# A change to a kernel

A Trainium2 kernel in raw Bass. Each change is traced through the code before it is run; then its result is given, and at the end why.

## The inputs

From the reference program:

~~~python
kernel_name = 'mk_decoder_postln_d1_seqx_r8_b22e7a'
~~~

The reference program's inputs, by name, type and shape:

~~~text
x: float32 [8, 256, 128]
ctx_1024: float32 [8, 64, 128]
mask_1x1xSxS2_fk1: float32 [1, 1, 256, 64]
L0_attn_Wq: float32 [128, 128]
L0_attn_bq: float32 [128]
L0_attn_Wk: float32 [128, 128]
L0_attn_bk: float32 [128]
L0_attn_Wv: float32 [128, 128]
L0_attn_bv: float32 [128]
L0_xattn_wq_w: float32 [128, 128]
L0_xattn_wq_b: float32 [128]
L0_xattn_wk_w: float32 [128, 128]
L0_xattn_wk_b: float32 [128]
L0_xattn_wv_w: float32 [128, 128]
L0_xattn_wv_b: float32 [128]
L0_xattn_dense_w: float32 [128, 128]
L0_xattn_dense_b: float32 [128]
L0_ffn_W1: float32 [128, 512]
L0_ffn_b1: float32 [512]
L0_ffn_W2: float32 [512, 128]
L0_ffn_b2: float32 [128]
~~~

## The kernel

This version passes the check below. Parts that the changes do not touch are left out, as marked.

~~~python
from contextlib import ExitStack
import concourse.bass as bass
from concourse import mybir
F32 = mybir.dt.float32
F32R = mybir.dt.float32r
ALU = mybir.AluOpType
ACT = mybir.ActivationFunctionType
AX = mybir.AxisListType
P = 128
B, S, D = 8, 256, 128
SC = 64
H, HD = 16, 8
FF = 512
QT = S // P
QUADS, HQ = 4, 4
PAIRS = H // 2
FC = FF // P
STRIP = 32
CELL = 16
QROWS = HQ * HD
NROWS = 3 * QROWS
MROWS = 2 * HQ
EPS = 1e-5
MASK_SCALE = -1e9
KSCALE = HD ** -0.5
WQ = [("wq", D), ("wqs", D), ("bq", 1), ("bqs", 1)]
WK = [("wk", D), ("wks", D), ("bk", 1), ("bks", 1)]
ROPE = [("cos", S), ("sin", S)]
WV = [("wv", D), ("bv", D), ("ident", P), ("head_of_row", HQ)]
CROSS = [("wqx", D), ("wkx", D), ("wvx", D), ("bqx", 1), ("bkx", 1), ("bvx", D), ("mask", S), ("key_of_row", SC)]
FFN = [("dense", D), ("w1", FF), ("w2", FC * D), ("b1", FC), ("dense_b", D), ("b2", D)]
def columns(fields):
    at, n = {}, 0
    for name, width in fields:
# ... lines 35 to 42 stand in the diff
        "qkp.7 qkp.5 M00.0 M10.0 v.4 E01.0 M11.1 E11.0 M01.1 E10.0 M30.1 M31.1 E21.1 E20.1 M00.2 E30.1 M30.2 "
        "mT2.2 E21.2 M01.3 M11.3 E30.2 Xm1.0 M00.4 E10.3 M21.4 M10.4 M31.4 Y0.0 Y1.0 E11.4 E21.4 E30.4 M21.5 "
        "M01.6 E01.5 E00.5 E20.5 E10.5 E30.5 PV1.5 Xm0.2 Xm1.2 M31.7 M11.7 E30.6 PV0.6 M30.7 E01.7 M20.7 E11.7 "
        "w1b.0 mT3.7 Y0.3 E31.7 Xm0.5 qx.6 w1a.1 pvx.5 w1a.2 x2T.3 w2.2 Y0.6 dn.5 mxT.7 w2.4 dn.7 w1a.6 w2.6 ",
    "s1":
        "kp.1 v.7 qkp.6 M30.0 M31.0 M21.0 E00.0 M20.1 E31.0 E20.0 M21.1 E01.1 mT3.1 M10.2 E00.1 E31.1 M11.2 "
        "E01.2 M21.3 M30.3 E20.2 E00.2 E31.2 Xm0.0 E20.3 M11.4 M01.4 E11.3 E01.3 E31.3 E01.4 M01.5 M10.5 M00.5 "
        "E31.4 M20.5 E31.5 M11.6 M10.6 Xm1.1 Xm0.1 E11.5 PV0.5 Y1.1 E01.6 M01.7 M00.7 M10.7 Xm0.3 Y1.2 PV1.6 "
        "E10.7 E00.7 Xm1.4 E21.7 E20.7 PV0.7 Y1.4 Xm1.5 mxT.5 Y1.5 x1T.7 qx.7 Xm1.6 mxT.6 a2T.5 Y1.6 pxT.6 Y0.7 "
        "x2T.5 x2T.6 w1b.7 ",
    "s2":
        "qp.0 qkp.2 qkp.4 v.6 M01.0 M11.0 M20.0 M10.1 E21.0 M00.1 E30.0 E10.1 M01.2 M31.2 E11.1 M20.2 M21.2 "
        "M20.3 M00.3 E10.2 E11.2 M10.3 M31.3 E21.3 E00.3 M20.4 E30.3 M30.4 E00.4 E10.4 E20.4 M30.5 M31.5 M11.5 "
        "M00.6 M30.6 M21.6 E21.5 M31.6 M20.6 E11.6 Y0.1 E20.6 E10.6 E21.6 E00.6 Xm1.3 Y0.2 E31.6 M21.7 pvT.6 "
        "Xm0.4 E30.7 Y1.3 Y0.4 PV1.7 pvT.7 Y0.5 dn.4 Xm0.6 Xm1.7 Xm0.7 a2T.6 Y1.7 a2T.7 w1b.6 ",
    "b0":
        "kp.0 qp.1 v.0 qkp.3 mT0.0 v.2 mT2.0 mT3.0 kxp.0 mT0.1 PV1.0 mT0.2 x1T.0 PV1.1 mT1.2 pvT.1 mT2.3 PV1.2 "
        "mT0.3 mT1.3 mT3.3 qx.1 mT0.4 PV0.3 mT1.4 pvT.3 mT3.4 qx.2 pvx.0 mT3.5 pxT.0 PV0.4 x1T.3 a2T.0 pvT.4 "
        "mT1.6 mT0.6 x1T.4 pvT.5 pvx.1 mxT.2 pxT.1 mT1.7 a2T.1 dn.1 mT2.7 w2.0 a2T.2 dn.2 pvx.3 x1T.6 pvx.4 dn.3 "
        "pxT.4 x2T.2 a2T.4 w1b.2 w1b.3 x2T.4 w1a.4 w1b.4 w1a.5 w2.5 w2.7 ",
    "b1":
        "v.1 v.3 v.5 mT1.0 vxb.0 mT1.1 PV0.0 mT2.1 pvT.0 vxa.0 PV0.1 qx.0 mT3.2 PV0.2 x1T.1 pvT.2 mxT.0 PV1.3 "
        "mT2.4 x1T.2 mT0.5 PV1.4 mT1.5 mT2.5 qx.3 dn.0 mxT.1 mT2.6 qx.4 mT3.6 x2T.0 mT0.7 w1a.0 x1T.5 qx.5 pvx.2 "
        "mxT.3 pxT.2 mxT.4 x2T.1 pxT.3 a2T.3 w1b.1 w2.1 pxT.5 w1a.3 pvx.6 w2.3 dn.6 pvx.7 pxT.7 w1b.5 x2T.7 "
        "w1a.7 ",
# ... lines 68 to 71 left out
        for before, use in enumerate(uses.split()):
# ... lines 73 to 76 left out
def build(nc, x_d, xT_d, ctxT_d, wq_d, wk_d, rope_d, wv_d, cross_d, ffn_d, out_d):
    with ExitStack() as ctx:
        def sb(name, shape):
            return ctx.enter_context(nc.sbuf_tensor(name, shape, F32))
        def psum(name, shape):
            return ctx.enter_context(nc.psum_tensor(name, shape, F32))
        def sem(name):
            return ctx.enter_context(nc.semaphore(name))
        def sems(name, n):
            return [sem(f"{name}{j}") for j in range(n)]
        z_self = [nc.dram_tensor(f"z_self{b}", [8, P, S], F32, kind="Internal").ap() for b in range(2)]
        z_qx = [nc.dram_tensor(f"z_qx{b}", [3, P, S], F32, kind="Internal").ap() for b in range(B)]
        z_kx = nc.dram_tensor("z_kx", [3, P, B, SC], F32, kind="Internal").ap()
# ... lines 90 to 95 left out
        def const(name):
            for array, fields in ((wq_pack, WQ), (wk_pack, WK), (rope_pack, ROPE), (wv_pack, WV), (cross_pack, CROSS), (ffn_pack, FFN)):
                at = columns(fields)[0]
                if name in at:
                    return array[:, at[name][0]:at[name][0] + at[name][1]]
            raise KeyError(name)
        xT = sb("xT_sb", [P, B, S])
        x_res = xT[:].rearrange("p b (t d) -> p b t d", d=D)
        qk = sb("qk", [P, B - 2, 2, S])
        v_rows = sb("v_rows", [P, B, S])
# ... lines 106 to 111 left out
        k_diag = sb("k_diag", [P, 2, HQ, QUADS, S])
        v_ones = sb("v_ones", [P, 2, QT, H, 3 * CELL])
        max_parts = sb("max_parts", [P, 2, QUADS, QT, STRIP])
        probs = sb("probs", [P, QUADS, HQ, QT, S])
# ... lines 116 to 120 left out
        x1_bias = sb("x1_bias", [P, B, QT, D])
# ... lines 122 to 124 left out
        kx_diag = sb("kx_diag", [P, 2, QUADS, HQ, SC])
        vx_ones = sb("vx_ones", [P, B, PAIRS, STRIP])
        maxx_parts = sb("maxx_parts", [P, 2, QT * QUADS, STRIP])
        probsx = sb("probsx", [P, PAIRS, S])
        ctxT = probsx[:, 0:B * 2 * SC // S, :].rearrange("p a (b j c) -> p (a b) j c", j=2, c=SC)
        attvT = sb("attvT", [P, 2, S])
        kx = attvT[:].rearrange("p j (b c) -> p (j b) c", c=SC)
        recip2 = sb("recip2", [P, QT * H])
        att2 = sb("att2", [P, QT, D])
        att2T = sb("att2T", [P, S])
        sum2 = sb("sum2", [P, QT, D])
        x2 = sb("x2", [P, QT, D])
        x2_bias = sb("x2_bias", [P, 2, QT, D])
        x2T = sb("x2T", [P, S])
        hT = sb("hT", [P, FC, S])
# ... lines 140 to 149 stand in the diff
        mask_hi = x2[:].rearrange("p t d -> p (t d)")
        key_of_row = sb("key_of_row", [P, 2 * SC])
        scores = psum("scores", [P, 3, 1024])
        bank = psum("bank", [P, 2, 512])
        written = {space: sem(f"written_{space}") for space in SPACES}
        read = {space: sem(f"read_{space}") for space in SPACES}
        def made(use, b):
            space, before = TURN[use, b]
            return written[space], before + 1
        def taken(use, b):
            space, before = TURN[use, b]
            return read[space], before + 1
# ... lines 162 to 164 left out
        def misc(use, b):
            at = SPACES.index(TURN[use, b][0])
            return scores[:, at, 0:512] if at < 3 else bank[:, at - 3, :]
        def score(use, b):
            return scores[:, SPACES.index(TURN[use, b][0]), :]
        y_zeroed = sem("y_zeroed")
        wq_in, wk_in, rope_in, wv_in, cross_in, ffn_in, ctxT_in = (
            sem(n) for n in ("wq_in", "wk_in", "rope_in", "wv_in", "cross_in", "ffn_in", "ctxT_in"))
        diag_zeroed, rows_zeroed, qx_zeroed = sems("diag_zeroed", 2), sem("rows_zeroed"), sem("qx_zeroed")
        v_cleared, vx_cleared, ones_placed, kx_cleared = sem("v_cleared"), sem("vx_cleared"), sem("ones_placed"), sem("kx_cleared")
        mask_step, consts_ready = sem("mask_step"), sem("consts_ready")
        xT_in, xres_in = sems("xT_in", 3), sem("xres_in")
        qk_swap_in = sem("qk_swap_in")
        first_terms, first_sum, first_hi, first_lo = (sems(n, 2) for n in ("first_terms", "first_sum", "first_hi", "first_lo"))
        first_low_out = sems("first_low_out", 2)
        rope_cos, rope_sin, rope_done = sem("rope_cos"), sem("rope_sin"), sem("rope_done")
        qk_hi_done, qk_lo_done = sem("qk_hi_done"), sem("qk_lo_done")
        z_hi_out, z_lo_out, q_in, k_in = sems("z_hi_out", 2), sem("z_lo_out"), sems("q_in", 2), sems("k_in", 2)
        diag_ready, kx_heads_in, v_placed = sems("diag_ready", 2), sems("kx_heads_in", 2), sems("v_placed", 2)
        max_hi_done, max_split = sems("max_hi_done", QUADS), sems("max_split", QUADS)
        recip1_done, sum1_done = sem("recip1_done"), sem("sum1_done")
        stats_done, aggr_done, rstd_done = (sems(n, 3) for n in ("stats_done", "aggr_done", "rstd_done"))
        eps_placed = sem("eps_placed")
        x1_done, x1b_done, qx_hi_done, qx_lo_done = sem("x1_done"), sem("x1b_done"), sem("qx_hi_done"), sem("qx_lo_done")
# ... lines 189 to 195 stand in the diff
            def load_wq():
                sp.dma_start(wq_pack[:], wq_d).then_inc(wq_in, 16)
            def load_wk():
                sp.dma_start(wk_pack[:], wk_d).then_inc(wk_in, 16)
            def load_rope():
                sp.dma_start(rope_pack[:], rope_d).then_inc(rope_in, 16)
            def load_cross():
                sp.dma_start(cross_pack[:], cross_d).then_inc(cross_in, 16)
            def load_ffn():
                sp.dma_start(ffn_pack[:], ffn_d).then_inc(ffn_in, 16)
            def load_ctxT():
                sp.dma_start(ctxT, ctxT_d).then_inc(ctxT_in, 16)
            def load_xT(b):
                sp.dma_start(xT[:, b, :], xT_d[:, b, :]).then_inc(xT_in[b], 16)
            def load_other_xT():
                sp.dma_start(xT[:, 2:B, :], xT_d[:, 2:B, :]).then_inc(xT_in[2], 16)
# ... lines 212 to 253 left out
            def load_k(b):
                rows_free(b, 1)
                k_image = z_self[b % 2][3:6].rearrange("s (r h g) c -> (s r) h g c", h=HQ, g=QUADS)
                if b < 2:
                    sp.wait_ge(diag_zeroed[b], 1)
                for h in range(HQ):
                    sp.dma_start(k_diag[h:NROWS:HQ, b % 2, h, :, :], k_image[:, h, :, :]).then_inc(k_in[b % 2], 16)
            def load_first_k():
                rows_free(0, 1)
                k_image = z_self[0][3:6].rearrange("s (r h g) c -> (s r) h g c", h=HQ, g=QUADS)
                sp.wait_ge(diag_zeroed[0], 1)
                for h in range(2):
                    sp.dma_start(k_diag[h:NROWS:HQ, 0, h, :, :], k_image[:, h, :, :]).then_inc(k_in[0], 16)
            def other_diag_heads():
# ... lines 268 to 274 stand in the diff
                sp.dma_start(kx_diag[rows, 1, :, :, :], kx_diag[rows, 0, :, :, :]).then_inc(kx_heads_in[1], 16)
            def load_x():
                for b in range(B):
                    for use in ("qp", "kp", "v") if b < 2 else ("qkp", "v"):
                        sp.wait_ge(*made(use, b))
                sp.dma_start(x_res, x_d).then_inc(xres_in, 16)
            def kx_image():
                z = z_kx.rearrange("s p b c -> p s (b c)")
                sp.wait_ge(kx_hi_done, 1)
                sp.dma_start(z[:, 1:3, :], kx_parts[:, 0:1, :, :].rearrange("p o b c -> p o (b c)").to_broadcast([P, 2, B * SC])
                             ).then_inc(kx_out, 16)
                sp.wait_ge(kx_lo_done, 1)
                sp.dma_start(z[:, 0, :], kx_parts[:, 1, :, :].rearrange("p b c -> p (b c)")).then_inc(kx_out, 16)
            def load_kx(b):
                k_image = z_kx[:, :, b, :].rearrange("s (r h g) c -> (s r) h g c", h=HQ, g=QUADS)
                sp.wait_ge(kx_out, 32)
# ... lines 291 to 294 left out
                for h in range(HQ):
                    sp.dma_start(kx_diag[h:NROWS:HQ, b % 2, :, h, :], k_image[:, h, :, :]).then_inc(kx_in[b % 2], 16)
# ... lines 297 to 299 left out
                             ).then_inc(qx_hi_out, 16)
            def qx_image_low(b):
                sp.wait_ge(qx_lo_done, b + 1)
                sp.dma_start(z_qx[b][2], qx_parts[:, 1, :]).then_inc(qx_lo_out, 16)
            def load_qx(b):
                sp.wait_ge(qx_hi_out, 16 * (b + 1))
                sp.wait_ge(qx_lo_out, 16 * (b + 1))
                sp.wait_ge(qx_zeroed, 1)
                if b > 1:
                    sp.wait_ge(*made("Y0", b - 2))
                    sp.wait_ge(*made("Y1", b - 2))
                sp.dma_start(qx_slots[0:NROWS, b % 2, :, :], z_qx[b].rearrange("s (r g) c -> (s r) g c", g=QUADS)
# ... lines 312 to 318 stand in the diff
            load_xT(1)
            load_other_xT()
            load_ctxT()
            first_image_low(0, 1)
            first_image_high(0, 0)
            first_image_low(0, 0)
            load_q(0)
            load_first_k()
            first_image_high(1, 1)
            first_image_low(1, 0)
            first_image_high(1, 0)
            first_image_low(1, 1)
# ... lines 331 to 393 left out
            store(0)
            qx_image_high(6)
            qx_image_low(6)
            load_qx(6)
            load_kx(7)
            qx_image_high(7)
            qx_image_low(7)
            load_qx(7)
            store(1)
            store(2)
            store(3)
            store(4)
# ... lines 406 to 412 stand in the diff
            qr_r, kd_r = q_rows[:].bitcast(F32R), k_diag[:].bitcast(F32R)
            qxs_r, kxd_r = qx_slots[:].bitcast(F32R), kx_diag[:].bitcast(F32R)
            mask_r, key_r = mask_parts[:].bitcast(F32R), key_of_row[:].bitcast(F32R).rearrange("p (o c) -> p o c", o=1)
            def written_by(mm, use, b):
                mm.then_inc(written[TURN[use, b][0]], 1)
            def warm_up():
                pe.wait_ge(y_zeroed, 1)
                for _ in range(3):
                    pe.matmul(bank[:, 1, 0:S], y[:, 0, :], y[:].rearrange("p t d -> p (t d)"), start=True, stop=True)
            def first_proj(b, j):
                use, w, w_in = ("qp", "kp")[j], ("wq", "wk")[j], (wq_in, wk_in)[j]
                pe.wait_ge(xT_in[b], 16)
# ... lines 425 to 427 left out
                o = misc(use, b)
                pe.matmul(o[:, 0:S], const(w), xT[:, b, :], start=True, stop=True)
                mm = pe.matmul(o[:, S:2 * S], const(w + "s"), xT[:, b, :], start=True, stop=True)
                written_by(mm, use, b)
            def qk_proj(b):
# ... lines 433 to 437 left out
                o = misc("qkp", b)
                pe.matmul(o[:, 0:S], const("wq"), xT[:, b, :], start=True, stop=True)
                mm = pe.matmul(o[:, S:2 * S], const("wk"), xT[:, b, :], start=True, stop=True)
                written_by(mm, "qkp", b)
            def v_proj(b):
# ... lines 443 to 446 left out
                for t in range(QT):
                    mm = pe.matmul(misc("v", b)[:, t * P:(t + 1) * P], xT[:, b, t * P:(t + 1) * P], const("wv"),
                                   start=True, stop=True)
                written_by(mm, "v", b)
            def max_scores(b, g, t):
# ... lines 452 to 456 left out
                for h in range(0, HQ, 2):
                    mm = pe.matmul(score(use, b)[:, h * S:(h + 2) * S], qr_r[0:NROWS, b % 2, g, t * P:(t + 1) * P],
                                   kd_r[0:NROWS, b % 2, h:h + 2, g, :], start=True, stop=True)
                written_by(mm, use, b)
            def max_transposes(b, g):
                pe.wait_ge(max_split[g], b + 1)
                pe.wait_ge(wv_in, 16)
                if TURN[f"mT{g}", b][1]:
                    pe.wait_ge(*earlier(f"mT{g}", b))
                mm = pe.transpose(misc(f"mT{g}", b)[0:QT * STRIP, 0:P], max_parts[:, b % 2, g, :, :], ident)
                written_by(mm, f"mT{g}", b)
            def exp_scores(b, g, half):
# ... lines 469 to 475 stand in the diff
                    for kt in range(QT):
                        mm = pe.matmul(score(use, b)[:, (2 * j + kt) * S:(2 * j + kt + 1) * S],
                                       kd_r[:, b % 2, 2 * half + j, g, kt * P:(kt + 1) * P], qr_r[:, b % 2, g, :],
                                       start=True, stop=True)
                written_by(mm, use, b)
            def pv(b, half):
                use = f"PV{half}"
                for g in (2 * half, 2 * half + 1):
                    pe.wait_ge(*taken(f"E{g}0", b))
                    pe.wait_ge(*taken(f"E{g}1", b))
                pe.wait_ge(v_placed[b % 2], b // 2 + 1)
                if TURN[use, b][1]:
                    pe.wait_ge(*earlier(use, b))
                for g in (2 * half, 2 * half + 1):
                    cell = slice(CELL, 3 * CELL) if g % 2 == 0 else slice(0, 2 * CELL)
                    for kt in range(QT):
                        for h in range(HQ):
                            mm = pe.matmul(misc(use, b)[STRIP * h:STRIP * (h + 1), 0:S], v_ones[:, b % 2, kt, HQ * g + h, cell],
                                           probs[:, g, h, kt, :], start=(g % 2 == 0 and kt == 0),
                                           stop=(g % 2 == 1 and kt == QT - 1), tile_position=(0, STRIP * h))
                written_by(mm, use, b)
            def pv_transposes(b):
                pe.wait_ge(*taken("PV0", b))
                pe.wait_ge(*taken("PV1", b))
                if TURN["pvT", b][1]:
                    pe.wait_ge(*earlier("pvT", b))
                for t in range(QT):
                    for half in range(2):
                        mm = pe.transpose(misc("pvT", b)[:, (2 * t + half) * P:(2 * t + half + 1) * P],
                                          ctxvT[:, half, t * P:(t + 1) * P], ident)
                written_by(mm, "pvT", b)
            def x1_transposes(b):
# ... lines 508 to 510 left out
                for t in range(QT):
                    mm = pe.transpose(misc("x1T", b)[:, t * P:(t + 1) * P], x1[:, t, :], ident)
                written_by(mm, "x1T", b)
            def qx_proj(b):
# ... lines 515 to 518 left out
                mm = pe.matmul(misc("qx", b)[:, 0:S], const("wqx"), x1T[:], start=True, stop=True)
                written_by(mm, "qx", b)
            def kx_proj():
# ... lines 522 to 525 left out
                mm = pe.matmul(misc("kxp", 0), const("wkx"), ctxT[:, :, 0, :], start=True, stop=True)
                written_by(mm, "kxp", 0)
            def vx_proj(part):
# ... lines 529 to 533 left out
                for b in range(4):
                    mm = pe.matmul(misc(use, 0)[:, b * P:(b + 1) * P], ctxT[:, 4 * part + b, :, :].rearrange("p j c -> p (j c)"),
                                   const("wvx"), start=True, stop=True)
                written_by(mm, use, 0)
            def maxx_scores(b, t):
# ... lines 539 to 541 left out
                pe.wait_ge(consts_ready, 1)
# ... lines 543 to 551 left out
            def maxx_transposes(b):
# ... lines 553 to 555 left out
                for t in range(QT):
                    mm = pe.transpose(misc("mxT", b)[:, t * P:(t + 1) * P], maxx_parts[:, b % 2, t * QUADS:(t + 1) * QUADS, :], ident)
# ... lines 558 to 571 left out
            def pvx(b):
# ... lines 573 to 578 left out
                for p in range(PAIRS):
                    h = p % HQ
                    mm = pe.matmul(misc("pvx", b)[STRIP * h:STRIP * (h + 1), (p // HQ) * S:(p // HQ + 1) * S],
                                   vx_ones[:, b, p, :], probsx[:, p, :], start=True, stop=True, tile_position=(0, STRIP * h))
                written_by(mm, "pvx", b)
            def pvx_transposes(b):
# ... lines 585 to 587 left out
                for t in range(QT):
                    for j in range(2):
                        mm = pe.transpose(misc("pxT", b)[:, (2 * t + j) * P:(2 * t + j + 1) * P],
                                          attvT[:, j, t * P:(t + 1) * P], ident)
                written_by(mm, "pxT", b)
            def att2_transposes(b):
# ... lines 594 to 596 left out
                for t in range(QT):
                    mm = pe.transpose(misc("a2T", b)[:, t * P:(t + 1) * P], att2[:, t, :], ident)
                written_by(mm, "a2T", b)
            def dense(b):
# ... lines 601 to 604 left out
                for t in range(QT):
                    mm = pe.matmul(misc("dn", b)[:, t * P:(t + 1) * P], att2T[:, t * P:(t + 1) * P], const("dense"),
                                   start=True, stop=True)
                written_by(mm, "dn", b)
            def x2_transposes(b):
                pe.wait_ge(x2_done, b + 1)
                if TURN["x2T", b][1]:
                    pe.wait_ge(*earlier("x2T", b))
                for t in range(QT):
                    mm = pe.transpose(misc("x2T", b)[:, t * P:(t + 1) * P], x2[:, t, :], ident)
                written_by(mm, "x2T", b)
            def ffn_up(b, half):
                use = ("w1a", "w1b")[half]
                pe.wait_ge(*taken("x2T", b))
                if TURN[use, b][1]:
# ... lines 620 to 626 stand in the diff
                pe.wait_ge(*taken("w1a", b))
                pe.wait_ge(*taken("w1b", b))
                if TURN["w2", b][1]:
# ... lines 630 to 636 stand in the diff
            first_proj(0, 1)
            first_proj(0, 0)
            first_proj(1, 1)
            first_proj(1, 0)
            qk_proj(7)
            qk_proj(5)
            v_proj(1)
            v_proj(7)
            qk_proj(2)
            qk_proj(6)
            qk_proj(4)
            v_proj(3)
# ... lines 649 to 962 left out
        def _(act):
# ... lines 964 to 973 left out
            def first_high(b, j):
# ... lines 975 to 978 left out
                nc.scalar.copy(qk_parts[:, 2 * j, :].bitcast(F32R), qk_rope[:, j, :]).then_inc(first_hi[j], 1)
# ... lines 980 to 983 left out
            def load_other_first_k():
# ... lines 985 to 987 left out
                k_image = z_self[0][3:6].rearrange("s (r h g) c -> (s r) h g c", h=HQ, g=QUADS)
                for h in range(2, HQ):
                    nc.scalar.dma_start(k_diag[h:NROWS:HQ, 0, h, :, :], k_image[:, h, :, :]).then_inc(k_in[0], 16)
            def diag_heads():
                act.wait_ge(wv_in, 16)
                act.wait_ge(diag_zeroed[0], 1)
                for h in range(HQ):
                    ins = nc.scalar.copy(k_diag[max_rows, 0, h, :, :].bitcast(F32R),
                                         const("head_of_row")[max_rows, h:h + 1].rearrange("p (g o) -> p g o", o=1)
                                         .to_broadcast([MROWS, QUADS, S]))
                ins.then_inc(diag_ready[0], 1)
            def kx_heads():
                act.wait_ge(wv_in, 16)
                act.wait_ge(kx_cleared, 1)
                for h in range(HQ):
                    ins = nc.scalar.copy(kx_diag[max_rows, 0, :, h, :].bitcast(F32R),
                                         const("head_of_row")[max_rows, h:h + 1].rearrange("p (g o) -> p g o", o=1)
                                         .to_broadcast([MROWS, QUADS, SC]))
                ins.then_inc(kx_heads_in[0], 1)
            def qk_copy(b):
# ... lines 1008 to 1010 left out
                nc.scalar.activation(qk[:, b - 2, 0, :], misc("qkp", b)[:, 0:S], ACT.Identity, bias=const("bq"))
                ins = nc.scalar.activation(qk[:, b - 2, 1, :], misc("qkp", b)[:, S:2 * S], ACT.Identity, bias=const("bk"))
                read_by(ins, "qkp", b)
            def v_copy(b):
                act.wait_ge(*made("v", b))
                ins = nc.scalar.copy(v_rows[:, b, :], misc("v", b)[:, 0:S])
                read_by(ins, "v", b)
            def maxT(b, g):
# ... lines 1019 to 1023 left out
                for t in range(QT):
                    ins = nc.scalar.copy(q_rows[max_rows, b % 2, g, t * P:(t + 1) * P].bitcast(F32R),
                                         misc(f"mT{g}", b)[t * STRIP:t * STRIP + MROWS, 0:P])
                read_by(ins, f"mT{g}", b)
            def exp(b, g, half):
# ... lines 1029 to 1032 left out
                ins = nc.scalar.activation(probs[:, g, 2 * half:2 * half + 2, :, :], score(use, b), ACT.Exp, scale=KSCALE)
                read_by(ins, use, b)
            def pv_copy(b, half):
# ... lines 1036 to 1038 left out
                ins = nc.scalar.copy(ctxvT[:, half, :], misc(f"PV{half}", b)[:, 0:S])
                read_by(ins, f"PV{half}", b)
            def x1T_copy(b):
# ... lines 1042 to 1044 left out
                ins = nc.scalar.copy(x1T[:], misc("x1T", b)[:, 0:S])
                read_by(ins, "x1T", b)
            def qx_copy(b):
# ... lines 1048 to 1051 left out
                nc.scalar.activation(qx_parts[:, 0, :].bitcast(F32R), misc("qx", b)[:, 0:S], ACT.Identity, bias=const("bqx")
                                     ).then_inc(qx_hi_done, 1)
                ins = nc.scalar.activation(qx_parts[:, 1, :], misc("qx", b)[:, 0:S], ACT.Identity, bias=const("bqx"))
                read_by(ins, "qx", b)
            def maxxT(b):
# ... lines 1057 to 1061 left out
                for g in range(QUADS):
                    ins = nc.scalar.copy(qx_slots[max_rows, b % 2, g, :].bitcast(F32R), misc("mxT", b)[STRIP * g:STRIP * g + MROWS, 0:S])
# ... lines 1064 to 1074 left out
            def pvx_copy(b):
                act.wait_ge(*made("pvx", b))
                if b:
                    act.wait_ge(*made("pxT", b - 1))
                else:
                    act.wait_ge(kx_hi_done, 1)
                    act.wait_ge(kx_lo_done, 1)
                ins = nc.scalar.copy(attvT[:], misc("pvx", b).rearrange("p (j c) -> p j c", j=2))
                read_by(ins, "pvx", b)
            def att2T_copy(b):
                act.wait_ge(*made("a2T", b))
                if b:
                    act.wait_ge(*made("dn", b - 1))
                ins = nc.scalar.copy(att2T[:], misc("a2T", b)[:, 0:S])
# ... lines 1089 to 1109 stand in the diff
            first_high(0, 1)
            first_image_high_k()
            first_high(0, 0)
            qk_copy(7)
            load_other_first_k()
            first_high(1, 1)
            v_copy(7)
            first_high(1, 0)
            qk_copy(2)
            qk_copy(5)
            v_copy(1)
            qk_copy(6)
# ... lines 1122 to 1325 left out
        def _(dve):
# ... lines 1327 to 1330 left out
            def clear_diag():
                nc.vector.memset(k_diag[:, 0, :, :, :], 0.0).then_inc(diag_zeroed[0], 1)
            def clear_parts():
                nc.vector.memset(stats[:, :, :, 6:8], 0.0)
                nc.vector.memset(stats[:, :, :, 8:9], D * EPS).then_inc(eps_placed, 1)
                nc.vector.memset(max_parts[:], 0.0)
                nc.vector.memset(maxx_parts[:], 0.0)
            def reduce(b, g, t):
# ... lines 1339 to 1342 left out
                out = (maxx_parts[:, b % 2, t * QUADS:(t + 1) * QUADS, MROWS:MROWS + HQ] if g == "x"
                       else max_parts[:, b % 2, g, t, MROWS:MROWS + HQ])
# ... lines 1345 to 1347 left out
            def split_max(b, g):
                dve.wait_ge(*taken(f"M{g}0", b))
                dve.wait_ge(*taken(f"M{g}1", b))
                exact = max_parts[:, b % 2, g, :, MROWS:MROWS + HQ].rearrange("p t (h o) -> p t h o", o=1)
                nc.vector.tensor_reduce(max_parts[:, b % 2, g, :, 0:HQ].bitcast(F32R), exact, AX.X, ALU.max, negate=True
                                        ).then_inc(max_hi_done[g], 1)
                dve.wait_ge(max_hi_done[g], b + 1)
                both = max_parts[:, b % 2, g, :, 0:2 * MROWS].rearrange("p t (a h) -> p t h a", a=2)[:, :, 0:HQ, :]
                nc.vector.tensor_reduce(max_parts[:, b % 2, g, :, HQ:MROWS], both, AX.X, ALU.add, negate=True
                                        ).then_inc(max_split[g], 1)
            def split_maxx(b):
                dve.wait_ge(*taken("Xm0", b))
                dve.wait_ge(*taken("Xm1", b))
                exact = maxx_parts[:, b % 2, :, MROWS:MROWS + HQ].rearrange("p t (h o) -> p t h o", o=1)
                nc.vector.tensor_reduce(maxx_parts[:, b % 2, :, 0:HQ].bitcast(F32R), exact, AX.X, ALU.max, negate=True
                                        ).then_inc(maxx_hi_done, 1)
                dve.wait_ge(maxx_hi_done, b + 1)
                both = maxx_parts[:, b % 2, :, 0:2 * MROWS].rearrange("p t (a h) -> p t h a", a=2)[:, :, 0:HQ, :]
# ... lines 1366 to 1383 stand in the diff
                use, bias = ("qp", "kp")[j], ("bq", "bk")[j]
                dve.wait_ge(rope_in, 16)
                dve.wait_ge((wq_in, wk_in)[j], 16)
                dve.wait_ge(*made(use, b))
                if b:
                    dve.wait_ge(first_sum[j], b)
                nc.vector.scalar_tensor_tensor(qk_cos[:, j, :], misc(use, b)[:, 0:S], const(bias), const("cos"), ALU.add, ALU.mult
                                               ).then_inc(first_terms[j], 1)
                ins = nc.vector.scalar_tensor_tensor(qk_sin[:, j, :], misc(use, b)[:, S:2 * S], const(bias + "s"), const("sin"),
                                                     ALU.add, ALU.mult)
                read_by(ins, use, b)
            def first_rotated(b, j):
# ... lines 1396 to 1400 left out
                nc.vector.tensor_tensor(qk_rope[:, j, :], qk_cos[:, j, :], qk_sin[:, j, :], ALU.add).then_inc(first_sum[j], 1)
# ... lines 1402 to 1407 left out
            def attention1(b):
# ... lines 1409 to 1411 left out
                pvT = misc("pvT", b).rearrange("p (h c) -> p h c", c=CELL)
# ... lines 1413 to 1417 left out
            def stats1(b):
                dve.wait_ge(sum1_done, b + 1)
                norm_stats(0, b, sum1)
            def normalize1(b):
# ... lines 1422 to 1424 left out
                normalize(0, b, sum1, x1, x1_done)
            def kx_split():
                dve.wait_ge(*made("kxp", 0))
                ins = nc.vector.tensor_scalar(kx, misc("kxp", 0).rearrange("p (b c) -> p b c", b=B), const("bkx"), KSCALE,
                                              ALU.add, ALU.mult)
# ... lines 1430 to 1432 left out
            def place_vx(part):
# ... lines 1434 to 1436 left out
                for j in range(2):
                    rows = slice(j * SC, (j + 1) * SC)
                    nc.vector.memset(vx_ones[rows, 4 * part:4 * part + 4, :, 16 * j + HD:16 * j + HD + 1], 1.0)
                    ins = nc.vector.tensor_tensor(
                        vx_ones[rows, 4 * part:4 * part + 4, :, 16 * j:16 * j + HD],
                        misc(use, 0)[rows, :].rearrange("p (b a j c) -> p b a j c", b=4, j=2, c=HD)[:, :, :, j, :],
                        const("bvx")[rows, :].rearrange("p (o a j c) -> p o a j c", o=1, j=2, c=HD)[:, :, :, j, :]
                        .to_broadcast([SC, 4, PAIRS, HD]), ALU.add)
                read_by(ins, use, 0)
            def mask_consts():
                dve.wait_ge(cross_in, 16)
                nc.vector.tensor_copy(key_of_row[:].rearrange("p (j c) -> p j c", c=SC).bitcast(F32R),
                                      const("key_of_row").rearrange("p (o c) -> p o c", o=1).to_broadcast([P, 2, SC]))
                nc.vector.tensor_scalar(mask_neg, const("mask"), MASK_SCALE, None, ALU.mult).then_inc(mask_step, 1)
# ... lines 1451 to 1454 left out
                nc.vector.tensor_tensor(mask_parts[SC:P, :].bitcast(F32R), mask_neg[SC:P, :], mask_hi[SC:P, :], ALU.subtract
                                        ).then_inc(consts_ready, 1)
            def attention2(b):
# ... lines 1458 to 1460 left out
                pvxT = misc("pxT", b).rearrange("p (h c) -> p h c", c=CELL)
                nc.vector.reciprocal(recip2[:], pvxT[:, :, HD]).then_inc(recip2_done, 1)
                dve.wait_ge(recip2_done, b + 1)
# ... lines 1464 to 1466 left out
            def residual2(b):
                dve.wait_ge(*made("dn", b))
                dve.wait_ge(x1b_done, b + 1)
                if b:
                    dve.wait_ge(x2_done, b)
                ins = nc.vector.tensor_tensor(sum2[:], misc("dn", b)[:, 0:S].rearrange("p (t d) -> p t d", t=QT), x1_bias[:, b, :, :], ALU.add)
                read_by(ins, "dn", b)
            def stats2(b):
                dve.wait_ge(*taken("dn", b))
                norm_stats(1, b, sum2)
            def normalize2(b):
                if b == 0:
                    dve.wait_ge(consts_ready, 1)
                else:
                    dve.wait_ge(x2b_done, b)
                    dve.wait_ge(*made("x2T", b - 1))
                normalize(1, b, sum2, x2, x2_done)
# ... lines 1484 to 1502 stand in the diff
            first_rotated(0, 1)
            first_products(0, 0)
            first_low(0, 1)
            first_rotated(0, 0)
            first_low(0, 0)
            first_products(1, 0)
            first_products(1, 1)
            clear_parts()
            first_rotated(1, 1)
            first_rotated(1, 0)
            first_low(1, 1)
            first_low(1, 0)
# ... lines 1515 to 1719 left out
        def _(pool):
            def clear_kx():
                nc.gpsimd.memset(minus_half[:], -0.5)
                nc.gpsimd.memset(kx_diag[:], 0.0).then_inc(kx_cleared, 1)
                nc.gpsimd.memset(vx_ones[:], 0.0).then_inc(vx_cleared, 1)
            def clear_v():
                nc.gpsimd.memset(v_ones[:], 0.0).then_inc(v_cleared, 1)
                pool.wait_ge(v_cleared, 1)
                nc.gpsimd.memset(v_ones[:, :, :, :, CELL + HD:CELL + HD + 1], 1.0).then_inc(ones_placed, 1)
            def clear_rows():
                nc.gpsimd.memset(q_rows[:], 0.0).then_inc(rows_zeroed, 1)
            def clear_qx():
                nc.gpsimd.memset(qx_slots[:], 0.0).then_inc(qx_zeroed, 1)
# ... lines 1733 to 1740 stand in the diff
                if b:
                    pool.wait_ge(x1_done, b)
                nc.gpsimd.tensor_tensor(sum1[:], att1[:], x_res[:, b, :, :], ALU.add).then_inc(sum1_done, 1)
            def x1_biased(b):
                pool.wait_ge(x1_done, b + 1)
                pool.wait_ge(ffn_in, 16)
                nc.gpsimd.tensor_tensor(x1_bias[:, b, :, :], x1[:], const("dense_b").rearrange("p (o d) -> p o d", o=1)
                                        .to_broadcast([P, QT, D]), ALU.add).then_inc(x1b_done, 1)
            def x2_biased(b):
                pool.wait_ge(x2_done, b + 1)
                if b > 1:
                    pool.wait_ge(*taken("w2", b - 2))
                nc.gpsimd.tensor_tensor(x2_bias[:, b % 2, :, :], x2[:], const("b2").rearrange("p (o d) -> p o d", o=1)
                                        .to_broadcast([P, QT, D]), ALU.add).then_inc(x2b_done, 1)
# ... lines 1755 to 1763 left out
            def rope_cosine(b):
# ... lines 1765 to 1770 left out
                for j in range(2):
                    ins = nc.gpsimd.tensor_tensor(qk_cos[:, j, :], qk[:, b - 2, j, :], const("cos"), ALU.mult)
                ins.then_inc(rope_cos, 1)
            def rope_sine(b):
# ... lines 1775 to 1779 left out
                for j in range(2):
                    ins = nc.gpsimd.tensor_tensor(qk_sin[:, j, :], qk_swapped[:, j, :], const("sin"), ALU.mult)
                ins.then_inc(rope_sin, 1)
            def rope_sum(b):
# ... lines 1784 to 1789 left out
                for j in range(2):
                    ins = nc.gpsimd.tensor_tensor(qk_rope[:, j, :], qk_cos[:, j, :], qk_sin[:, j, :], ALU.add)
# ... lines 1792 to 1811 left out
            def place_v(b):
# ... lines 1813 to 1815 left out
                if b > 1:
                    pool.wait_ge(*made("PV0", b - 2))
                    pool.wait_ge(*made("PV1", b - 2))
                nc.gpsimd.tensor_tensor(
                    v_ones[:, b % 2, :, :, CELL:CELL + HD], v_rows[:, b, :].rearrange("p (t h c) -> p t h c", t=QT, c=HD),
                    const("bv").rearrange("p (o h c) -> p o h c", o=1, c=HD).to_broadcast([P, QT, H, HD]), ALU.add
# ... lines 1822 to 1922 left out
def shape_constants():
# ... lines 1924 to 1931 left out
    return {
# ... lines 1933 to 1935 left out
        "head_of_row": (row[:, None] % HQ == np.arange(HQ)[None, :]).astype(np.float32),
        "key_of_row": (row[:, None] % SC == np.arange(SC)[None, :]).astype(np.float32),
    }
def kernel(**inputs):
# ... lines 1940 to 1955 left out
    parts.update(
# ... lines 1957 to 1961 left out
        w1=a["L0_ffn_W1"], w2=a["L0_ffn_W2"].reshape(FC, P, D).transpose(1, 0, 2).reshape(P, FC * D),
        bqx=column(a["L0_xattn_wq_b"][plain]), bkx=column(a["L0_xattn_wk_b"][plain]), b1=column(a["L0_ffn_b1"]),
# ... lines 1964 to 1966 left out
    arrays = {
        "x": np.ascontiguousarray(a["x"].reshape(B, QT, P, D).transpose(2, 0, 1, 3)),
# ... lines 1969 to 1975 left out
    out = nc.dram_tensor("out", (P, B, QT, D), F32, kind="ExternalOutput").ap()
    build(nc, *args, out)
    return run_bass_kernel_spmd(nc, [arrays], core_ids=[0]).results[0]["out"].transpose(1, 2, 0, 3).reshape(B, S, D)
~~~

## The check

Each version is built for the chip and then run in the instruction-level simulator with its race detector on. The run must end, and the outputs must be finite and agree with the reference within bounds. A version can fail by a data race, a semaphore race, a deadlock, NaN or inf, wrong values, a read of memory that it has not written, or a refusal by the build. The simulator fills memory that was never written with NaN and refuses most reads of bytes that still belong to an earlier tile.

## Change 1, to the kernel above

~~~diff
--- before.py
+++ after.py
@@ -35,8 +35,12 @@
         at[name] = (n, width)
         n += width
     return at, n
-def real(b):
-    return 0 <= b < B
+def turn(b):
+    return int(b > 2 and b % 2 == 1)
+def place_of(n, b):
+    return n + turn(b) if n == 2 else n
+def last_in_turn(b):
+    return max((e for e in range(b) if turn(e) == turn(b)), default=None)
 SPACES = ("s0", "s1", "s2", "b0", "b1")
 USES = {
     "s0":
@@ -140,10 +144,15 @@
         kx_parts = hT[:].rearrange("p (s j) (b c) -> p s (j b) c", s=2, c=SC)
         sum3 = sb("sum3", [P, QT, D])
         y = sb("y", [P, QT, D])
+        room = probs[:].rearrange("p g h t s -> p (g h t s)")
+        x2T_of = (x2T[:], room[:, 0:S])
+        hT_of = (hT[:], room[:, S:(FC + 1) * S].rearrange("p (c s) -> p c s", c=FC))
+        y_of = (y[:], room[:, (FC + 1) * S:(FC + 2) * S].rearrange("p (t d) -> p t d", t=QT))
+        sum3_of = (sum3[:], room[:, (FC + 2) * S:(FC + 3) * S].rearrange("p (t d) -> p t d", t=QT))
         warm = sb("warm", [P, 1])
-        stats = sb("stats", [P, 3, QT, 9])
-        mean_var = sb("mean_var", [P, 3, QT, 2])
-        rstd = sb("rstd", [P, 3, QT])
+        stats = sb("stats", [P, 4, QT, 9])
+        mean_var = sb("mean_var", [P, 4, QT, 2])
+        rstd = sb("rstd", [P, 4, QT])
         minus_half = sb("minus_half", [P, QT])
         mask_neg = sum3[:].rearrange("p t d -> p (t d)")
         mask_parts = sb("mask_parts", [P, S])
@@ -189,7 +198,7 @@
         qx_hi_out, qx_lo_out, qx_in = sem("qx_hi_out"), sem("qx_lo_out"), sems("qx_in", 2)
         kx_hi_done, kx_lo_done, kx_out, kx_in = sem("kx_hi_done"), sem("kx_lo_done"), sem("kx_out"), sems("kx_in", 2)
         maxx_hi_done, maxx_split = sem("maxx_hi_done"), sem("maxx_split")
-        recip2_done, x2_done, x2b_done, y_done, stored = sem("recip2_done"), sem("x2_done"), sem("x2b_done"), sem("y_done"), sem("stored")
+        recip2_done, x2_done, x2b_done, y_done, stored = sem("recip2_done"), sem("x2_done"), sem("x2b_done"), sem("y_done"), sems("stored", 2)
         block = ctx.enter_context(nc.Block())
         @block.sync
         def _(sp):
@@ -268,7 +277,8 @@
                 sp.wait_ge(diag_ready[0], 1)
                 sp.wait_ge(diag_zeroed[1], 1)
                 rows = slice(NROWS, NROWS + MROWS)
-                sp.dma_start(k_diag[rows, 1, :, :, :], k_diag[rows, 0, :, :, :]).then_inc(diag_ready[1], 16)
+                for h in range(HQ):
+                    sp.dma_start(k_diag[rows, 1, h, :, :], k_diag[rows, 0, h, :, :]).then_inc(diag_ready[1], 16)
             def other_kx_heads():
                 sp.wait_ge(kx_heads_in[0], 1)
                 rows = slice(NROWS, NROWS + MROWS)
@@ -312,7 +322,7 @@
                              ).then_inc(qx_in[b % 2], 16)
             def store(b):
                 sp.wait_ge(y_done, b + 1)
-                sp.dma_start(out_d[:, b, :, :], y[:]).then_inc(stored, 16)
+                sp.dma_start(out_d[:, b, :, :], y_of[turn(b)]).then_inc(stored[turn(b)], 16)
             load_wk()
             load_wq()
             load_rope()
@@ -406,7 +416,8 @@
             store(5)
             store(6)
             store(7)
-            sp.wait_ge(stored, 16 * B)
+            for side in range(2):
+                sp.wait_ge(stored[side], 16 * sum(turn(b) == side for b in range(B)))
         @block.tensor
         def _(pe):
             ident = const("ident")
@@ -469,7 +480,7 @@
                 use = f"E{g}{half}"
                 pe.wait_ge(*taken(f"mT{g}", b))
                 if b < 2:
-                    pe.wait_ge(diag_ready[b], 16 if b else 1)
+                    pe.wait_ge(diag_ready[b], 16 * HQ if b else 1)
                 if TURN[use, b][1]:
                     pe.wait_ge(*earlier(use, b))
                 for j in range(2):
@@ -620,7 +631,7 @@
                     pe.wait_ge(*earlier(use, b))
                 for j in range(2):
                     c = 2 * half + j
-                    mm = pe.matmul(misc(use, b)[:, j * S:(j + 1) * S], const("w1")[:, c * P:(c + 1) * P], x2T[:],
+                    mm = pe.matmul(misc(use, b)[:, j * S:(j + 1) * S], const("w1")[:, c * P:(c + 1) * P], x2T_of[turn(b)],
                                    start=True, stop=True)
                 written_by(mm, use, b)
             def ffn_down(b):
@@ -630,7 +641,7 @@
                     pe.wait_ge(*earlier("w2", b))
                 for t in range(QT):
                     for c in range(FC):
-                        mm = pe.matmul(misc("w2", b)[:, t * P:(t + 1) * P], hT[:, c, t * P:(t + 1) * P],
+                        mm = pe.matmul(misc("w2", b)[:, t * P:(t + 1) * P], hT_of[turn(b)][:, c, t * P:(t + 1) * P],
                                        const("w2")[:, c * D:(c + 1) * D], start=(c == 0), stop=(c == FC - 1))
                 written_by(mm, "w2", b)
             warm_up()
@@ -1089,21 +1100,29 @@
                 read_by(ins, "a2T", b)
             def x2T_copy(b):
                 act.wait_ge(*made("x2T", b))
-                if b:
-                    act.wait_ge(*made("w1a", b - 1))
-                    act.wait_ge(*made("w1b", b - 1))
-                ins = nc.scalar.copy(x2T[:], misc("x2T", b)[:, 0:S])
+                e = last_in_turn(b)
+                if e is not None:
+                    act.wait_ge(*made("w1a", e))
+                    act.wait_ge(*made("w1b", e))
+                elif b:
+                    act.wait_ge(*made("PV0", B - 1))
+                    act.wait_ge(*made("PV1", B - 1))
+                ins = nc.scalar.copy(x2T_of[turn(b)], misc("x2T", b)[:, 0:S])
                 read_by(ins, "x2T", b)
             def relu(b, half):
                 use = ("w1a", "w1b")[half]
                 act.wait_ge(*made(use, b))
-                if b:
-                    act.wait_ge(*made("w2", b - 1))
+                e = last_in_turn(b)
+                if e is not None:
+                    act.wait_ge(*made("w2", e))
+                elif b:
+                    act.wait_ge(*made("PV0", B - 1))
+                    act.wait_ge(*made("PV1", B - 1))
                 else:
                     act.wait_ge(kx_out, 32)
                 for j in range(2):
                     c = 2 * half + j
-                    ins = nc.scalar.activation(hT[:, c, :], misc(use, b)[:, j * S:(j + 1) * S], ACT.Relu, bias=const("b1")[:, c:c + 1])
+                    ins = nc.scalar.activation(hT_of[turn(b)][:, c, :], misc(use, b)[:, j * S:(j + 1) * S], ACT.Relu, bias=const("b1")[:, c:c + 1])
                 read_by(ins, use, b)
             load_first_xT()
             load_wv()
@@ -1366,18 +1385,20 @@
                 nc.vector.tensor_reduce(maxx_parts[:, b % 2, :, HQ:MROWS], both, AX.X, ALU.add, negate=True
                                         ).then_inc(maxx_split, 1)
             def norm_stats(n, b, src):
+                k = place_of(n, b)
                 dve.wait_ge(eps_placed, 1)
                 for t in range(QT):
-                    ins = nc.vector.bn_stats(stats[:, n, t, 0:6], src[:, t, :])
+                    ins = nc.vector.bn_stats(stats[:, k, t, 0:6], src[:, t, :])
                 ins.then_inc(stats_done[n], 1)
                 dve.wait_ge(stats_done[n], b + 1)
                 for t in range(QT):
-                    ins = nc.vector.bn_aggr(mean_var[:, n, t, :], stats[:, n, t, :])
+                    ins = nc.vector.bn_aggr(mean_var[:, k, t, :], stats[:, k, t, :])
                 ins.then_inc(aggr_done[n], 1)
             def normalize(n, b, src, out, out_done):
+                k = place_of(n, b)
                 dve.wait_ge(rstd_done[n], b + 1)
                 for t in range(QT):
-                    ins = nc.vector.tensor_scalar(out[:, t, :], src[:, t, :], mean_var[:, n, t, 0:1], rstd[:, n, t:t + 1],
+                    ins = nc.vector.tensor_scalar(out[:, t, :], src[:, t, :], mean_var[:, k, t, 0:1], rstd[:, k, t:t + 1],
                                                   ALU.subtract, ALU.mult)
                 ins.then_inc(out_done, 1)
             def first_products(b, j):
@@ -1484,19 +1505,27 @@
             def residual3(b):
                 dve.wait_ge(*made("w2", b))
                 dve.wait_ge(x2b_done, b + 1)
-                if b:
-                    dve.wait_ge(y_done, b)
+                e = last_in_turn(b)
+                if e is not None:
+                    dve.wait_ge(y_done, e + 1)
+                elif b:
+                    dve.wait_ge(*made("PV0", B - 1))
+                    dve.wait_ge(*made("PV1", B - 1))
                 else:
                     dve.wait_ge(consts_ready, 1)
-                ins = nc.vector.tensor_tensor(sum3[:], misc("w2", b)[:, 0:S].rearrange("p (t d) -> p t d", t=QT), x2_bias[:, b % 2, :, :], ALU.add)
+                ins = nc.vector.tensor_tensor(sum3_of[turn(b)], misc("w2", b)[:, 0:S].rearrange("p (t d) -> p t d", t=QT), x2_bias[:, b % 2, :, :], ALU.add)
                 read_by(ins, "w2", b)
             def stats3(b):
                 dve.wait_ge(*taken("w2", b))
-                norm_stats(2, b, sum3)
+                norm_stats(2, b, sum3_of[turn(b)])
             def normalize3(b):
-                if b:
-                    dve.wait_ge(stored, 16 * b)
-                normalize(2, b, sum3, y, y_done)
+                e = last_in_turn(b)
+                if e is not None:
+                    dve.wait_ge(stored[turn(b)], 16 * sum(turn(a) == turn(b) for a in range(b)))
+                elif b:
+                    dve.wait_ge(*made("PV0", B - 1))
+                    dve.wait_ge(*made("PV1", B - 1))
+                normalize(2, b, sum3_of[turn(b)], y_of[turn(b)], y_done)
             clear_y()
             clear_diag()
             first_products(0, 1)
@@ -1733,8 +1762,9 @@
             def clear_diag():
                 nc.gpsimd.memset(k_diag[:, 1, :, :, :], 0.0).then_inc(diag_zeroed[1], 1)
             def inverse_std(n, b):
+                k = place_of(n, b)
                 pool.wait_ge(aggr_done[n], b + 1)
-                nc.gpsimd.tensor_tensor(rstd[:, n, :], mean_var[:, n, :, 1], minus_half[:], ALU.pow).then_inc(rstd_done[n], 1)
+                nc.gpsimd.tensor_tensor(rstd[:, k, :], mean_var[:, k, :, 1], minus_half[:], ALU.pow).then_inc(rstd_done[n], 1)
             def residual1(b):
                 pool.wait_ge(*taken("pvT", b))
                 pool.wait_ge(xres_in, 16)
~~~

### Trace

1. Hunks in order.
 - `real` is removed. `turn`, `place_of` and `last_in_turn` are added.
 - `room` is a flat view of `probs`. The pairs `x2T_of`, `hT_of`, `y_of` and `sum3_of` hold the old buffer and a slice of `room`. `stats`, `mean_var` and `rstd` grow from 3 to 4 places.
 - `stored` becomes two semaphores.
 - `other_diag_heads`: one DMA becomes `HQ` DMAs on `diag_ready[1]`.
 - `store` and the final wait use `y_of` and `stored` by side.
 - `exp_scores`: threshold 16 becomes `16 * HQ`.
 - `ffn_up` and `ffn_down` read `x2T_of` and `hT_of`.
 - `x2T_copy` and `relu` get new waits and new destinations.
 - `norm_stats`, `normalize` and `inverse_std` index place `k`.
 - `residual3`, `stats3` and `normalize3` get new buffers and waits.

2. Helpers. `turn(b)` is 1 for b = 3, 5, 7 and 0 for 0, 1, 2, 4, 6. `last_in_turn` gives 0:None, 1:0, 2:1, 3:None, 4:2, 5:3, 6:4, 7:5. So `elif b` is reached only at b = 3, and the final `else` only at b = 0. No printed line calls `real`; whether a left-out line does cannot be seen.

3. Views. `probs` has 4·4·2·256 = 8192 elements per partition. The `room` slices are 0:256, 256:1280, 1280:1536 and 1536:1792. They are disjoint, and all lie in g = 0, which spans 0:2048. The shapes are [P,S], [P,4,S], [P,2,128] and [P,2,128], equal to those of their partners. All are fp32 SBUF at multiples of 4 bytes, legal for ScalarE and VectorE writes, TensorE reads and a DMA source. SBUF growth is 72 + 16 + 8 = 96 bytes per partition before any padding; the full total cannot be formed from the printed lines.

4. Can a side-1 write meet attention still using `probs`? The g = 0 part is last written by exps E00.7 and E01.7 and last read by PV0.7. `pv` waits `taken("E00", 7)` and `taken("E01", 7)` before its matmuls, and `written_by(mm, use, b)` increments at the last one. `x2T_copy(3)`, `relu(3)`, `residual3(3)` and `normalize3(3)` each wait `made("PV0", 7)` and `made("PV1", 7)`. The increment sits on the matmul itself, and the Trainium skill states that matmuls complete in program order, so all of that half's reads are over. The exp writes precede it through `taken`. Batches 5 and 7 come later on the same engines, so this overlap is closed.

5. Do the new waits at b = 3 make a cycle? ACT stops in `x2T_copy(3)` until PV0.7 and PV1.7 are made. If PE needed that copy before reaching `pv(7, ·)`, the run would hang. In `s2` the order is `Y1.3 Y0.4 PV1.7 pvT.7 Y0.5`; in `s1` it is `E20.7 PV0.7 Y1.4 Xm1.5 mxT.5 Y1.5`. The cross scores Y0.5 and Y1.5 feed `probsx`, which `pvx(5)` multiplies. In `s0` the order is `pvx.5 w1a.2 x2T.3`. Following space order, PV1.7 precedes Y0.5, PV0.7 precedes Y1.5, both precede pvx.5, and that precedes x2T.3. `x2T_copy(3)` already waits `made("x2T", 3)`, so both PVs are made by then. The waits inside `pvx` are left out, but its data need fixes that direction. `relu(3)`, `residual3(3)` and `normalize3(3)` come later in the same chain, so they add no cycle.

6. `x2T` reuse. At b = 4 the copy waits for w1a.2 and w1b.2, the previous side-0 readers; at b = 5 for those of batch 3; at b = 7 for those of batch 5. At b = 1 and 2 it waits for b − 1 as before. `ffn_up` waits `taken("x2T", b)` and reads `x2T_of[turn(b)]`, the side just written.

7. `hT` reuse. `relu(4)` waits w2.2, `relu(6)` w2.4, `relu(5)` w2.3 and `relu(7)` w2.5. `ffn_down(b)` waits `taken` of w1a and w1b, so all four chunks are written. The alias `kx_parts` is on the old `hT` only, and `relu(0)` still waits `kx_out` 32.

8. `sum3` and the norm places. For n = 2, `k` is 2 or 3; n = 0 and 1 keep their own index. `clear_parts` fills `stats[:, :, :, 6:8]` and `8:9` over all four places, under `eps_placed`.
 `residual3(4)` waits `y_done` 3, so `normalize3(2)` has finished reading `sum3`, `mean_var` place 2 and `rstd` place 2. `residual3(5)` waits 4, `residual3(6)` waits 5 and `residual3(7)` waits 6. `stats3(b)` waits `taken("w2", b)`, which follows `residual3(b)`, so `bn_stats` and `bn_aggr` overwrite nothing live. The Pool read of `mean_var` by `inverse_std(2, e)` precedes `rstd_done`, and that precedes `normalize(2, e)`. The Pool write of `rstd[:, k]` follows `aggr_done`, which follows the old reader. Thresholds `b + 1` on `stats_done`, `aggr_done` and `rstd_done` still count every batch, each raised by one engine.
 `mask_neg` shares only the old `sum3`; `residual3(0)` keeps `consts_ready`.

9. `y` and `stored`. `normalize3` waits by b: 1 needs `stored[0]` 16, 2 needs 32, 4 needs 48 (batches 0, 1, 2), 6 needs 64; 5 needs `stored[1]` 16 and 7 needs 32. Could two stores in flight fill one count, as the Trainium skill warns for a shared DMA semaphore? `store(4)` waits `y_done` 5, and that increment comes from `normalize3(4)`, after `stored[0]` 48. The other same-side pairs follow the same chain, so one transfer per side is open. Stores of opposite sides use separate semaphores. The final waits are 16·5 = 80 and 16·3 = 48, matching the stores issued.

10. `diag_ready[1]`. Four DMAs copy rows 96 to 103, one h each, [8, 4, 256] on both ends, to disjoint destinations. Each gives 16, so the total is 64, and `exp_scores(1, …)` waits `16 * HQ` = 64. No partial threshold appears in print; 64 is reached only when all four have landed. The source was written by `diag_heads`, and the SP wait on `diag_ready[0]` covers its last copy on strict-FIFO ScalarE. The `diag_zeroed[1]` wait covers the destination memset. The `load_k` rows stop at 95.

11. Weakened waits: does another buffer lean on the removed b − 1 waits? `x2_bias` keeps `taken("w2", b - 2)` and `x2b_done`. `x2` keeps `x2b_done` and `made("x2T", b - 1)`. PSUM spaces keep `earlier`. `warm_up` reads the old `y`, first rewritten by `normalize3(0)`, whose route is unchanged. None depended on the removed waits.

12. Weighing. The riskiest new access is the side-1 write into `probs` at batch 3. It is closed by `act.wait_ge(*made("PV0", B - 1))` and its DVE twins, and the space order shows those waits can be met. Counts, slots and shapes agree. The remaining risk lies in left-out lines: a use of `real`, another alias of `probs`, or another wait on `diag_ready[1]`. The forecast is that the version passes.

Verdict before the run: it passes the check (chance of passing: 88 in 100).

### Result

The version passed the check.

## Why change 1 passed

A near version deadlocked:

~~~text
DeadlockException: Deadlock detected!
simulate(): machine quiescent with 14 timeline(s) still parked — deadlock:
  Core 0: PE waits for ACT, ACT waits for PE.
  Core 0: PE is stuck at I-2261 (Matmult, kernel.py:596): read_b1 (Sem109) is 39 and must be >= 40. ACT I-3339 (TensorCopy, kernel.py:1104) would add 1, but ACT is stuck at it; 14 more instructions would add to it.
  Core 0: ACT is stuck at I-3339 (TensorCopy, kernel.py:1104): written_s2 (Sem102) is 55 and must be >= 56. PE I-2321 (Matmult, kernel.py:499) would add 1, but comes 48 instructions after I-2261, where PE is stuck; 10 more instructions would add to it.
[cut]
~~~

From that version to this one (the hunks that bear on the fault; 8 others are left out):

~~~diff
--- before.py
+++ after.py
@@ -36,6 +36,10 @@
         n += width
     return at, n
-def real(b):
-    return 0 <= b < B
+def turn(b):
+    return int(b > 2 and b % 2 == 1)
+def place_of(n, b):
+    return n + turn(b) if n == 2 else n
+def last_in_turn(b):
+    return max((e for e in range(b) if turn(e) == turn(b)), default=None)
 SPACES = ("s0", "s1", "s2", "b0", "b1")
 USES = {
@@ -1096,25 +1101,27 @@
             def x2T_copy(b):
                 act.wait_ge(*made("x2T", b))
-                if b % 2:
+                e = last_in_turn(b)
+                if e is not None:
+                    act.wait_ge(*made("w1a", e))
+                    act.wait_ge(*made("w1b", e))
+                elif b:
                     act.wait_ge(*made("PV0", B - 1))
                     act.wait_ge(*made("PV1", B - 1))
-                if b > 1:
-                    act.wait_ge(*made("w1a", b - 2))
-                    act.wait_ge(*made("w1b", b - 2))
-                ins = nc.scalar.copy(x2T_of[b % 2], misc("x2T", b)[:, 0:S])
+                ins = nc.scalar.copy(x2T_of[turn(b)], misc("x2T", b)[:, 0:S])
                 read_by(ins, "x2T", b)
             def relu(b, half):
                 use = ("w1a", "w1b")[half]
                 act.wait_ge(*made(use, b))
-                if b > 1:
-                    act.wait_ge(*made("w2", b - 2))
-                elif b == 0:
-                    act.wait_ge(kx_out, 32)
-                else:
+                e = last_in_turn(b)
+                if e is not None:
+                    act.wait_ge(*made("w2", e))
+                elif b:
                     act.wait_ge(*made("PV0", B - 1))
                     act.wait_ge(*made("PV1", B - 1))
+                else:
+                    act.wait_ge(kx_out, 32)
                 for j in range(2):
                     c = 2 * half + j
-                    ins = nc.scalar.activation(hT_of[b % 2][:, c, :], misc(use, b)[:, j * S:(j + 1) * S], ACT.Relu, bias=const("b1")[:, c:c + 1])
+                    ins = nc.scalar.activation(hT_of[turn(b)][:, c, :], misc(use, b)[:, j * S:(j + 1) * S], ACT.Relu, bias=const("b1")[:, c:c + 1])
                 read_by(ins, use, b)
             load_first_xT()
@@ -1497,20 +1506,25 @@
                 dve.wait_ge(*made("w2", b))
                 dve.wait_ge(x2b_done, b + 1)
-                if b == 0:
-                    dve.wait_ge(consts_ready, 1)
-                elif b == 1:
+                e = last_in_turn(b)
+                if e is not None:
+                    dve.wait_ge(y_done, e + 1)
+                elif b:
                     dve.wait_ge(*made("PV0", B - 1))
                     dve.wait_ge(*made("PV1", B - 1))
                 else:
-                    dve.wait_ge(y_done, b - 1)
-                ins = nc.vector.tensor_tensor(sum3_of[b % 2], misc("w2", b)[:, 0:S].rearrange("p (t d) -> p t d", t=QT), x2_bias[:, b % 2, :, :], ALU.add)
+                    dve.wait_ge(consts_ready, 1)
+                ins = nc.vector.tensor_tensor(sum3_of[turn(b)], misc("w2", b)[:, 0:S].rearrange("p (t d) -> p t d", t=QT), x2_bias[:, b % 2, :, :], ALU.add)
                 read_by(ins, "w2", b)
             def stats3(b):
                 dve.wait_ge(*taken("w2", b))
-                norm_stats(2, b, sum3_of[b % 2])
+                norm_stats(2, b, sum3_of[turn(b)])
             def normalize3(b):
-                if b > 1:
-                    dve.wait_ge(stored, 16 * (b - 1))
-                normalize(2, b, sum3_of[b % 2], y_of[b % 2], y_done)
+                e = last_in_turn(b)
+                if e is not None:
+                    dve.wait_ge(stored[turn(b)], 16 * sum(turn(a) == turn(b) for a in range(b)))
+                elif b:
+                    dve.wait_ge(*made("PV0", B - 1))
+                    dve.wait_ge(*made("PV1", B - 1))
+                normalize(2, b, sum3_of[turn(b)], y_of[turn(b)], y_done)
             clear_y()
             clear_diag()
~~~

The likeliest break is ACT stopping in `x2T_copy` at its waits for PV0.7 and PV1.7 before PE has issued both; the message reports PV1.7 as the one missing.

In the near version `if b % 2:` puts that wait at b = 1. The message shows the cycle. ACT's copy needs `written_s2` >= 56, and PV1.7 is the 56th use of `s2`. PE is stuck needing `read_b1` >= 40, and x2T.1 is the 40th use of `b1`, so the read missing is the copy that ACT cannot make. PE's stuck matmult is likely the pxT.3 transpose, the 41st use. PV1.7's matmult comes 48 instructions later on PE.

The new version has `return int(b > 2 and b % 2 == 1)`, so batch 1 stays in the old buffers and the first PV wait falls at b = 3. There ACT first waits `made("x2T", 3)`. PV1.7 precedes Y0.5 in `s2`, PV0.7 precedes Y1.5 in `s1`, and pvx.5, which needs both Y results, precedes x2T.3 in `s0`. Both PVs are therefore made before that copy can start.

The rule comes from code and message: an in-order engine may not wait for work that its partner issues behind an instruction needing a result that this engine makes only after that wait. `last_in_turn` keeps the reuse waits correct for the uneven split.

On a chip. No chip run of this version is shown, and a pass in the simulator leaves that open.

The trace in hindsight. The forecast was right. Step 5 decided it: it saw that a PV.7 wait could close a cycle between ACT and PE, and ordered x2T.3 behind both PVs. Recounted: PV1.7 is use 56 of `s2`; `stored` thresholds 16, 32, 48, 64 on side 0 and 16, 32 on side 1; final waits 80 and 48; growth 96 bytes; `diag_ready[1]` 64. Step 5 rested on the left-out waits of `pvx` and on use order standing for PE order. Step 12's doubts, a remaining call of `real`, another alias of `probs` or another wait on `diag_ready[1]`, are settled by the pass as far as the check sees.

To carry over. When a second buffer is borrowed from memory that an earlier stage still uses, check for the first batch on it that the release being awaited is issued before any instruction that needs a result the waiting engine makes only after that wait.
